# A change to a kernel

A Trainium2 kernel in raw Bass. Each change is traced through the code before it is run; then its result is given, and at the end why.

## The inputs

The reference program's inputs, by name, type and shape:

~~~text
L0_attn_x: float32 [4, 2048, 512]
L0_attn_ln_g: float32 [512]
L0_attn_ln_b: float32 [512]
L0_attn_W_qkv: float32 [512, 1536]
L0_attn_b_qkv: float32 [1536]
L0_attn_W_gate: float32 [512, 512]
L0_attn_b_gate: float32 [512]
L0_attn_W_proj: float32 [512, 512]
L0_attn_b_proj: float32 [512]
L0_ffn_U1: float32 [512, 128]
L0_ffn_V1: float32 [128, 2048]
L0_ffn_b1: float32 [2048]
L0_ffn_U2: float32 [2048, 128]
L0_ffn_V2: float32 [128, 512]
L0_ffn_b2: float32 [512]
~~~

## The kernel

This version passes the check below. Parts that the changes do not touch are left out, as marked.

~~~python
import concourse.bass as bass
from concourse import mybir
from contextlib import ExitStack
F32 = mybir.dt.float32
F32R = mybir.dt.float32r
ALU = mybir.AluOpType
ACT = mybir.ActivationFunctionType
AX = mybir.AxisListType
P = 128
BATCHES = 4
SEQ = 2048
DM = 512
HEAD = 32
DFF = 2048
RANK = 128
KT = DM // P
HPG = P // HEAD
FT = DFF // P
PAIRS = FT // 2
CHUNKS = BATCHES * SEQ // P
POSITIONS = SEQ // P
GROUP = 2 * P
GROUPS = CHUNKS // 2
EPS = 1e-5
NH = DM // HEAD
class Chunk:
    def __init__(self, p, off):
        self.p, self.off = p, off
        self.slot = off % 4
        self.half = off % 2
        m = 4 * p + off if isinstance(p, int) else None
        self.exists = m is None or 0 <= m < CHUNKS
        self.first = m is not None and m < BATCHES
        self.row = (p + off // 4) * P
    def done(self, per=1, i=1):
        return self.p * (4 * per) + (per * self.off + i)
    def dmas(self):
        return self.p * 16 + 16 * (self.off // 4 + 1)
    def turned(self):
        return self.dmas() - (16 if self.slot == 0 else 0)
class Group:
    def __init__(self, p, off):
        self.p, self.off = p, off
        g = 2 * p + off if isinstance(p, int) else None
        self.exists = g is None or 0 <= g < GROUPS
    def done(self, per=1, i=1):
        return self.p * (2 * per) + (per * self.off + i)
    def chunk(self, a):
        return Chunk(self.p, 2 * self.off + a)
def wait(eng, sem, value):
    if isinstance(value, int) and value <= 0:
        return
    eng.wait_ge(sem, value)
def is_last(p):
    return isinstance(p, int) and p == POSITIONS
def steps(step):
    for p in range(POSITIONS + 1):
        for b in range(BATCHES):
            step(p, b)
def block_kernel(nc, x, ln_g, ln_b, w_qkv, b_qkv, w_gate, b_gate, w_proj, b_proj,
                 u1, v1, b1, u2, v2, b2, x_turned, out, carry_dram, rows_dram):
    ctx = ExitStack()
    with ctx:
        def sb(name, shape, dt=F32):
            return ctx.enter_context(nc.sbuf_tensor(name, shape, dt))
        def sb_over(name, over, shape, dt):
            with nc.sbuf_tensor(name, shape, F32) as first:
                pass
            return first, sb(over, shape, dt)
        def sem(name):
            return ctx.enter_context(nc.semaphore(name))
        wx_hi, wx_lo = sb("wx_hi", [P, KT, 4, DM], F32R), sb("wx_lo", [P, KT, 4, DM], F32R)
        wp_hi, wp_lo = sb("wp_hi", [P, KT, DM], F32R), sb("wp_lo", [P, KT, DM], F32R)
        u1_hi, u1_lo = sb("u1_hi", [P, KT, RANK], F32R), sb("u1_lo", [P, KT, RANK], F32R)
# ... lines 75 to 77 left out
        GATE, KEY, QUERY, VALUE = range(4)
# ... lines 79 to 91 left out
        zs = sb("zs", [P, DM])
        gate = sb("gate", [P, DM])
        keys = sb("keys", [P, 2, DM])
        values = sb("values", [P, 2, DM])
        queries = sb("queries", [P, DM])
        key_hi, key_lo = sb("key_hi", [P, DM], F32R), sb("key_lo", [P, DM], F32R)
# ... lines 98 to 109 left out
        x1t_hi, x1t_lo = sb("x1t_hi", [P, KT, GROUP], F32R), sb("x1t_lo", [P, KT, GROUP], F32R)
        pt_hi, pt_lo = sb("pt_hi", [P, GROUP], F32R), sb("pt_lo", [P, GROUP], F32R)
        qt_hi, qt_lo = pt_hi, pt_lo
        SLOTS = 4
# ... lines 114 to 116 left out
        def bank(name):
            return ctx.enter_context(nc.psum_tensor(name, [P, DM], F32))
        scores = ctx.enter_context(nc.psum_tensor("scores", [P, HPG * DM], F32))
        ps_t, ps_c, ps_d, ps_b = (scores[:, j * DM:(j + 1) * DM] for j in range(HPG))
# ... lines 121 to 123 left out
        ps_h = [bank("ps_h0"), bank("ps_h1")]
        ps_q = bank("ps_q")
        def state_of(c, turn=0):
            return state[:, (4 * c.p + c.off + BATCHES * (turn - 1)) % (BATCHES + 1), :, :]
        def state_cols(c):
            return ps_q[:, GROUP + c.half * KT * HEAD:GROUP + (c.half + 1) * KT * HEAD]
# ... lines 130 to 150 left out
        tiles = [(wg_v[k, :, :], wx_hi[:, k, GATE, :], wx_lo[:, k, GATE, :], None, None) for k in range(KT)]
        for group, third in ((KEY, 1), (QUERY, 0), (VALUE, 2)):
# ... lines 153 to 168 left out
        FIRST = 4 * KT
        early_tiles = range(FIRST, FIRST + 3)
        late_tiles = [range(FIRST + 3, FIRST + 9), range(FIRST + 9, FIRST + 12), range(FIRST + 12, len(tiles))]
        RING = 6
# ... lines 173 to 176 left out
        def stage_of(t):
            return t if t < FIRST else t % RING
        def stage(t):
            return stages[stage_of(t)]
        turned_tiles = range(FIRST, FIRST + KT)
        def tile_landed(eng, t):
            here = [u for u in range(t + 1) if stage_of(u) == stage_of(t)]
            eng.wait_ge(stage_in[stage_of(t)], sum(16 * KT if u in turned_tiles else 16 for u in here))
        with_bias = [t for t, tile in enumerate(tiles) if tile[4] is not None]
        bias_order = [KEY, QUERY, VALUE]
# ... lines 187 to 189 left out
        def _(sp):
            def load_x(c):
                if not c.exists:
                    return
                wait(sp, s["x1_steps"], Chunk(c.p, c.off - 4).done(3, 1))
                sp.dma_start(xs[:, c.slot, :], x[c.slot, bass.ds(c.row, P), :]).then_inc(x_in[c.slot], 16)
                if c.p or c.off:
                    wait(sp, s["zt_ready"], Chunk(c.p, c.off - 2).done())
                    sp.dma_start(xt[:, c.half, :, :].rearrange(flat), x_turned[c.slot, c.row // P, :, :])\
                        .then_inc(xt_in[c.slot], 16)
            def means_out(c):
                if c.exists:
                    sp.wait_ge(s["x_stats"], c.done(2, 2))
                    sp.dma_start(rows_dram[c.slot, :].rearrange("(t a) -> t a", a=1), small[:, c.slot, 2:3])\
                        .then_inc(rows_out[c.slot], 16)
            def means_in(c):
                if c.exists:
                    sp.wait_ge(rows_out[c.slot], c.turned())
                    wait(sp, s["z_ready"], Chunk(c.p, c.off - 2).done())
                    sp.dma_start(rows[:, c.half, :],
                                 rows_dram[c.slot, :].rearrange("(a t) -> a t", a=1).broadcast_to([P, P]))\
                        .then_inc(rows_in[c.slot], 16)
            def store(c):
                sp.wait_ge(s["result_ready"], c.done())
                sp.dma_start(out[c.slot, bass.ds(c.row, P), :], x1s[:, c.slot, :]).then_inc(stored[c.slot], 16)
# ... lines 215 to 219 left out
            def load_tiles(ts):
                for t in ts:
                    src, slot = tiles[t][0], stage(t)
                    if t >= FIRST:
                        before = t % RING if t < FIRST + RING else t - RING
                        sp.wait_ge(s["stage_lo"], before + 1)
                        used = sum(w <= before for w in with_bias)
                        if used:
# ... lines 228 to 233 left out
                    dst = slot if len(src.shape) == 2 else slot.rearrange("p (k n) -> p k n", k=src.shape[1])
                    sp.dma_start(dst, src).then_inc(stage_in[stage_of(t)], 16)
            load_x(Chunk(0, 0))
            load_tiles(range(2 * KT))
# ... lines 238 to 269 left out
        def _(pool):
            E = nc.gpsimd
# ... lines 272 to 285 left out
            def tiny(out_, a, b, op, sem_):
                E.tensor_tensor(out_, a, b, op).then_inc(sem_, 1)
            def small_stats(c):
# ... lines 289 to 291 left out
                pool.wait_ge(s["x_stats"], c.done(2, 2))
                wait(pool, s["value_ready"], Chunk(c.p, c.off - 4).done())
                tiny(r[:, 0:1], var, eps_col[:, :], ALU.add, done)
                pool.wait_ge(done, c.done(5, 1))
# ... lines 296 to 301 left out
            def center(c):
                if not c.exists:
                    return
                mine = xt[:, c.half, :, :]
                pool.wait_ge(xt_in[c.slot], c.turned())
                pool.wait_ge(rows_in[c.slot], c.turned())
                E.tensor_tensor(mine, mine, rows[:, c.half, :].unsqueeze(1).broadcast_to([P, KT, P]),
                                ALU.subtract).then_inc(s["z_ready"], 1)
            def add_bias(c):
                if c.exists:
                    pool.wait_ge(s["x_stats"], c.done(2, 1))
                    if not (c.p or c.off):
                        pool.wait_ge(s["z_ready"], c.done())
                    E.tensor_tensor(xs[:, c.slot, :], xs[:, c.slot, :], bias_proj[:, :], ALU.add)\
                        .then_inc(s["xb_ready"], 1)
# ... lines 317 to 320 left out
            def h_tail(g, i):
                pool.wait_ge(s["h_hi_ready"], g.done(PAIRS, i + 1))
                E.tensor_tensor(h_lo[:, i % SLOTS, :], h_full[:, i % SLOTS, :], h_hi[:, i % SLOTS, :].bitcast(F32),
                                ALU.subtract).then_inc(s["h_lo_ready"], 1)
            def step(p, b):
                n, c, d = Chunk(p, b), Chunk(p, b - 1), Chunk(p, b - 2)
                ffn = Group(p, (b - 3) // 2) if b % 2 else Group(p, (b - 4) // 2)
                pairs = range(4) if b % 2 else range(4, 8)
                if d.exists:
                    pool.wait_ge(s["z1_ready"], d.done())
                    E.tensor_tensor(x1s[:, d.slot, :], x1s[:, d.slot, :], bias_out[:, :], ALU.add)\
                        .then_inc(s["x1b_ready"], 1)
                add_bias(n)
                if n.exists:
                    eps_wide = eps_col[:, :].broadcast_to([P, DM])
                    pool.wait_ge(s["key_steps"], n.done(3, 3))
                    E.tensor_tensor(keys[:, n.half, :], keys[:, n.half, :], eps_wide, ALU.add)\
                        .then_inc(s["key_ready"], 1)
                if n.exists:
                    pool.wait_ge(s["key_hi_ready"], n.done())
                    E.tensor_tensor(key_lo[:, :], keys[:, n.half, :], key_hi[:, :].bitcast(F32),
                                    ALU.subtract).then_inc(s["key_lo_ready"], 1)
                center(Chunk(p, b + 1))
                if ffn.exists and not is_last(p):
# ... lines 345 to 348 left out
                if c.exists:
                    pool.wait_ge(s["x1_steps"], c.done(3, 3))
                    wait(pool, s["z1_ready"], d.done())
                    tiny(small1[:, 0:1], moments1[:, 1:2], eps_col[:, :], ALU.add, s["x1_small"])
                    pool.wait_ge(s["x1_small"], c.done(2, 1))
# ... lines 354 to 357 left out
        def _(act):
            E = nc.scalar
            act.dma_start(bias[:, GATE, :], b_gate.rearrange("(a n) -> a n", a=1).broadcast_to([P, DM]))\
                .then_inc(s["gate_bias"], 16)
            act.wait_ge(s["vectors_turned"], 1)
            E.activation(cols[:, :], ps_q[:, 0:FT + 2 * KT], ACT.Copy).then_inc(s["cols_ready"], 1)
            act.wait_ge(s["cols_ready"], 1)
            def z_head(c):
                if c.exists:
                    if c.p or c.off:
                        act.wait_ge(s["z_ready"], c.done())
                        act.wait_ge(s["value_done"], Chunk(c.p, c.off - 1).done())
                        turned = xt[:, c.half, :, :].rearrange(flat)
                    else:
                        act.wait_ge(s["tz_done"], c.done())
                        turned = ps_t[:, :]
                    E.activation(zt_hi[:, :, :].rearrange(flat), turned, ACT.Copy).then_inc(s["zt_hi_ready"], 1)
            def tile_heads(ts):
                for t in ts:
                    _, hi, _, k, _ = tiles[t]
                    tile_landed(act, t)
                    scale = 1.0 if k is None else g_cols[:, k:k + 1]
                    E.activation(hi, stage(t), ACT.Copy, scale=scale).then_inc(s["stage_hi"], 1)
            tile_heads(range(KT))
            z_head(Chunk(0, 0))
# ... lines 383 to 390 left out
            act.dma_start(bias_out[:, :], b2.rearrange("(a n) -> a n", a=1).broadcast_to([P, DM]))\
                .then_inc(s["late_biases"], 16)
            def gelu(g, i):
                act.wait_ge(s["h_done"], g.done(PAIRS, i + 1))
                for a in range(2):
                    last = E.activation(h_full[:, i % SLOTS, a * GROUP:(a + 1) * GROUP],
                                        ps_h[i % 2][:, a * GROUP:(a + 1) * GROUP], ACT.Gelu_apprx_tanh,
                                        bias=b1_cols[:, 2 * i + a:2 * i + a + 1])
                last.then_inc(s["h_full_ready"], 1)
            def step(p, b):
                n, c, d = Chunk(p, b), Chunk(p, b - 1), Chunk(p, b - 2)
                ffn = Group(p, (b - 3) // 2) if b % 2 else Group(p, (b - 4) // 2)
                pairs = range(4) if b % 2 else range(4, 8)
                if c.exists:
                    act.wait_ge(s["tq_done"], c.done())
                    E.activation(query_t[:, :, :].rearrange(flat), ps_t[:, :], ACT.Copy)\
                        .then_inc(s["query_t_ready"], 1)
                if n.exists:
                    act.wait_ge(s["gate_evac"], n.done())
                    E.activation(gate[:, :], gate[:, :], ACT.Sigmoid, accum_out=gate_sum[:, :])\
                        .then_inc(s["gate_sig"], 1)
                if isinstance(p, int) and 4 * p + b == 0:
                    tile_heads(early_tiles)
                if d.exists:
                    act.wait_ge(s["tx_done"], d.done())
                    E.activation(x1t_hi[:, :, d.half * P:(d.half + 1) * P],
                                 ps_t[:, :].rearrange("p (k n) -> p k n", k=KT), ACT.Copy)\
                        .then_inc(s["x1t_hi_ready"], 1)
                if b % 2 and ffn.exists:
                    act.wait_ge(s["p_done"], ffn.done())
                    E.activation(pt_hi[:, :], ps_h[1][:, 0:GROUP], ACT.Copy).then_inc(s["pt_hi_ready"], 1)
                if ffn.exists and b % 2 == 0:
                    gelu(ffn, pairs[0])
                if n.exists:
                    act.wait_ge(s["key_ready"], n.done())
                    E.activation(key_hi[:, :], keys[:, n.half, :], ACT.Copy).then_inc(s["key_hi_ready"], 1)
                if ffn.exists:
                    gelu(ffn, pairs[0 if b % 2 else 1])
                if c.exists:
                    act.wait_ge(s["ot_done"], c.done())
                    E.activation(ot_hi[:, :, :], out_cols, ACT.Copy)\
                        .then_inc(s["ot_hi_ready"], 1)
                if n.exists:
                    act.wait_ge(s["tk_done"], n.done())
                    E.activation(key_t[:, :, :].rearrange(flat), ps_a[:, :], ACT.Copy)\
                        .then_inc(s["key_t_ready"], 1)
                z_head(Chunk(p, b + 1))
                if ffn.exists:
                    if b % 2:
                        gelu(ffn, pairs[1])
                    gelu(ffn, pairs[2])
                    gelu(ffn, pairs[3])
                    if b % 2 == 0:
                        act.wait_ge(s["qacc_done"], ffn.done())
                        E.activation(qt_hi[:, :], ps_q[:, 0:GROUP], ACT.Copy).then_inc(s["qt_hi_ready"], 1)
                if isinstance(p, int) and 4 * p + b < 3:
                    tile_heads(late_tiles[b])
            steps(step)
        @block.vector
        def _(dve):
            E = nc.vector
            def x_stats_wait(c):
                if c.exists:
                    dve.wait_ge(x_in[c.slot], c.dmas())
                    before = Chunk(c.p, c.off - 4)
                    wait(dve, s["x_small"], before.done(5, 5))
                    if before.exists:
                        wait(dve, rows_out[c.slot], before.turned())
            def x_stats(c):
                if c.exists:
                    E.bn_stats(stats[:, c.slot, :], xs[:, c.slot, :]).then_inc(s["x_stats"], 1)
            def x_moments(c):
                if c.exists:
                    E.bn_aggr(small[:, c.slot, 2:4], stats[:, c.slot, :]).then_inc(s["x_stats"], 1)
            E.memset(state[:, :, :, :].rearrange("p b k n -> p (b k n)"), 0.0).then_inc(s["state_zero"], 1)
            def first_stats(m):
                x_stats_wait(Chunk(0, m))
                x_stats(Chunk(0, m))
                dve.wait_ge(s["x_stats"], 2 * m + 1)
                x_moments(Chunk(0, m))
            first_stats(0)
            dve.wait_ge(s["x_stats"], 2)
            E.tensor_scalar(zs[:, :], xs[:, 0, :], small[:, 0, 2:3], None, ALU.subtract).then_inc(s["z_ready"], 1)
            dve.wait_ge(s["cols_ready"], 1)
            def z_tail(c):
                if c.exists:
                    dve.wait_ge(s["zt_hi_ready"], c.done())
                    turned = xt[:, c.half, :, :].rearrange(flat) if c.p or c.off else ps_t[:, :]
                    E.tensor_tensor(zt_lo[:, :, :].rearrange(flat), turned,
                                    zt_hi[:, :, :].rearrange(flat).bitcast(F32), ALU.subtract)\
                        .then_inc(s["zt_ready"], 1)
            def tile_tails(ts):
                for t in ts:
                    _, hi, lo, k, _ = tiles[t]
                    dve.wait_ge(s["stage_hi"], t + 1)
                    if k is None:
                        E.tensor_tensor(lo, stage(t), hi.bitcast(F32), ALU.subtract)\
                            .then_inc(s["stage_lo"], 1)
                    else:
                        E.scalar_tensor_tensor(out=lo, in0=stage(t), scalar=g_cols[:, k:k + 1],
                                               in1=hi.bitcast(F32), op0=ALU.mult, op1=ALU.subtract)\
                            .then_inc(s["stage_lo"], 1)
            tile_tails(range(KT))
            z_tail(Chunk(0, 0))
            tile_tails(range(KT, 10))
            first_stats(1)
            tile_tails(range(10, FIRST))
            def add_rows(i):
                dve.wait_ge(s["biases"], 16 * 3)
                dve.wait_ge(s["stage_bias"], KT * (i + 1))
                mine = bias[:, bias_order[i], :]
                E.tensor_tensor(mine, bias_banks[i][:, :], mine, ALU.add).then_inc(s["bias_ready"], 1)
                dve.wait_ge(s["bias_ready"], i + 1)
            def squared_relu(n, done, chain, ps, group, dst, between=lambda: None):
                dve.wait_ge(done, n.done())
                E.scalar_tensor_tensor(out=dst, in0=ps[:, :], scalar=small[:, n.slot, 4:5],
                                       in1=bias[:, group, :], op0=ALU.mult, op1=ALU.add).then_inc(chain, 1)
                dve.wait_ge(chain, n.done(3, 1))
                E.scalar_tensor_tensor(out=dst, in0=dst, scalar=gate_scale[:, 1:2], in1=gate[:, :],
                                       op0=ALU.mult, op1=ALU.mult).then_inc(chain, 1)
                between()
                dve.wait_ge(chain, n.done(3, 2))
                E.scalar_tensor_tensor(out=dst, in0=dst, scalar=0.0, in1=dst, op0=ALU.max, op1=ALU.mult)\
                    .then_inc(chain, 1)
            def h_head(g, i, tail=False):
                dve.wait_ge(s["h_full_ready"], g.done(PAIRS, i + 1))
                E.tensor_copy(h_hi[:, i % SLOTS, :], h_full[:, i % SLOTS, :]).then_inc(s["h_hi_ready"], 1)
                if tail:
                    dve.wait_ge(s["h_hi_ready"], g.done(PAIRS, i + 1))
                    dve.wait_ge(s["h_lo_ready"], g.done(PAIRS, i))
                    E.tensor_tensor(h_lo[:, i % SLOTS, :], h_full[:, i % SLOTS, :], h_hi[:, i % SLOTS, :].bitcast(F32),
                                    ALU.subtract).then_inc(s["h_lo_ready"], 1)
            def step(p, b):
                n, c, d = Chunk(p, b), Chunk(p, b - 1), Chunk(p, b - 2)
                ffn = Group(p, (b - 3) // 2) if b % 2 else Group(p, (b - 4) // 2)
                pairs = range(4) if b % 2 else range(4, 8)
                finishing = is_last(p)
                def x1t_tail():
                    if d.exists:
                        dve.wait_ge(s["x1t_hi_ready"], d.done())
                        part = slice(d.half * P, (d.half + 1) * P)
                        E.tensor_tensor(x1t_lo[:, :, part], ps_t[:, :].rearrange("p (k n) -> p k n", k=KT),
                                        x1t_hi[:, :, part].bitcast(F32), ALU.subtract).then_inc(s["x1t_ready"], 1)
                if n.exists:
                    dve.wait_ge(s["gate_done"], n.done())
                    if not c.exists:
                        dve.wait_ge(s["gate_bias"], 16)
                    dve.wait_ge(s["x_small"], n.done(5, 2))
                    E.scalar_tensor_tensor(out=gate[:, :], in0=ps_a[:, :], scalar=small[:, n.slot, 1:2],
                                           in1=bias[:, GATE, :], op0=ALU.mult, op1=ALU.add)\
                        .then_inc(s["gate_evac"], 1)
                    dve.wait_ge(s["gate_sig"], n.done())
                    E.tensor_scalar(gate_scale[:, 0:1], gate_sum[:, :], 1.0 / DM, EPS, ALU.mult, ALU.add)\
                        .then_inc(s["gate_scale_ready"], 1)
                    dve.wait_ge(s["gate_scale_ready"], n.done(2, 1))
                    E.reciprocal(gate_scale[:, 1:2], gate_scale[:, 0:1]).then_inc(s["gate_scale_ready"], 1)
                    dve.wait_ge(s["gate_scale_ready"], n.done(2, 2))
                    dve.wait_ge(s["x_small"], n.done(5, 5))
                    if not c.exists:
                        add_rows(0)
                    squared_relu(n, s["key_done"], s["key_steps"], ps_b, KEY, keys[:, n.half, :],
                                 x1t_tail)
                else:
                    x1t_tail()
                if b % 2:
                    g = Group(p, (b - 5) // 2)
                    for a in range(2):
                        if g.exists:
                            r = g.chunk(a)
                            ps = (ps_c, ps_d)[a]
                            dve.wait_ge(s["result_done"], g.done(2, a + 1))
                            dve.wait_ge(s["x1b_ready"], r.done())
                            E.tensor_tensor(x1s[:, r.slot, :], ps[:, :], x1s[:, r.slot, :], ALU.add)\
                                .then_inc(s["result_ready"], 1)
                if n.exists:
                    if c.exists:
                        dve.wait_ge(s["tq_done"], c.done())
                    else:
                        add_rows(1)
                    squared_relu(n, s["query_done"], s["query_steps"], ps_a, QUERY, queries[:, :])
                if b % 2 and ffn.exists:
                    dve.wait_ge(s["pt_hi_ready"], ffn.done())
                    E.tensor_tensor(pt_lo[:, :], ps_h[1][:, 0:GROUP], pt_hi[:, :].bitcast(F32), ALU.subtract)\
                        .then_inc(s["pt_ready"], 1)
                if c.exists:
                    dve.wait_ge(s["scores_done"], c.done())
                    blocks = HPG * KT
                    E.tensor_tensor(probs[:, :, :].rearrange("p j (k t) -> p (j k) t", k=KT),
                                    scores[:, :].rearrange("p (g t) -> p g t", g=blocks),
                                    causal.unsqueeze(1).broadcast_to([P, blocks, P]), ALU.mult)\
                        .then_inc(s["probs_ready"], 1)
                if ffn.exists:
                    h_head(ffn, pairs[0], finishing)
                    if b % 2 == 0:
                        h_head(ffn, pairs[1], finishing)
                if n.exists:
                    if not c.exists:
                        add_rows(2)
                    dve.wait_ge(s["value_done"], n.done())
                    E.scalar_tensor_tensor(out=values[:, n.half, :], in0=ps_a[:, :],
                                           scalar=small[:, n.slot, 4:5], in1=bias[:, VALUE, :],
                                           op0=ALU.mult, op1=ALU.add).then_inc(s["value_ready"], 1)
                if isinstance(p, int) and 4 * p + b == 0:
                    tile_tails(early_tiles)
                ahead = Chunk(p, b + 2)
                x_stats_wait(ahead)
                x_stats(ahead)
                if ahead.exists:
                    dve.wait_ge(s["x_stats"], ahead.done(2, 1))
                x_moments(ahead)
                if c.exists:
                    dve.wait_ge(s["state_done"], c.done())
                    E.tensor_tensor(state_of(c, 1).rearrange(flat), state_cols(c), state_of(c).rearrange(flat),
                                    ALU.add).then_inc(s["state_ready"], 1)
                if c.exists:
                    dve.wait_ge(s["ot_hi_ready"], c.done())
                    E.tensor_tensor(ot_lo[:, :, :], out_cols, ot_hi[:, :, :].bitcast(F32), ALU.subtract)\
                        .then_inc(s["ot_ready"], 1)
                z_tail(Chunk(p, b + 1))
                if ffn.exists:
                    if b % 2:
                        h_head(ffn, pairs[1], finishing)
                    h_head(ffn, pairs[2], finishing)
                    h_head(ffn, pairs[3], finishing)
                if n.exists:
                    den_steps = s["den_steps"]
                    dve.wait_ge(s["sums_done"], n.done())
                    if c.exists:
                        dve.wait_ge(carry_out[c.slot], c.dmas())
                    if n.first:
                        E.tensor_copy(key_sums[:, :], ps_a[:, :]).then_inc(den_steps, 1)
                    else:
                        dve.wait_ge(s["carry_in"], Chunk(n.p, n.off - 4).done(16, 16))
                        E.tensor_tensor(key_sums[:, :], ps_a[:, :], key_sums[:, :], ALU.add).then_inc(den_steps, 1)
# ... lines 625 to 631 left out
                    dve.wait_ge(den_steps, n.done(6, 3))
                    E.tensor_scalar(den[:, 1, :], den[:, 0, :], EPS, None, ALU.add).then_inc(den_steps, 1)
                    dve.wait_ge(den_steps, n.done(6, 4))
                    E.reciprocal(den[:, 2, :], den[:, 1, :]).then_inc(den_steps, 1)
# ... lines 636 to 640 left out
                if c.exists:
# ... lines 642 to 650 left out
                    dve.wait_ge(s["x1_steps"], c.done(3, 2))
                    wait(dve, s["x1_small"], d.done(2, 2))
                    E.bn_aggr(moments1[:, :], stats1[:, :]).then_inc(s["x1_steps"], 1)
                    dve.wait_ge(s["x1_small"], c.done(2, 2))
                    if d.exists:
                        dve.wait_ge(s["tx_done"], d.done())
                    elif not c.p and not c.off:
                        dve.wait_ge(s["tz_done"], 1)
                    E.tensor_scalar(zs[:, :], x1s[:, c.slot, :], moments1[:, 0:1], small1[:, 1:2],
                                    ALU.subtract, ALU.mult).then_inc(s["z1_ready"], 1)
                if ffn.exists and b % 2 == 0:
                    dve.wait_ge(s["qt_hi_ready"], ffn.done())
# ... lines 663 to 668 left out
        def _(pe):
            E = nc.tensor
            def product(ps, weights, moving, start=True, stop=True):
                last = len(weights) - 1
                for i, ((wh, wl), (mh, ml)) in enumerate(zip(weights, moving)):
                    E.matmul(ps, wh, mh, start=start and i == 0, stop=False)
                    E.matmul(ps, wh, ml, start=False, stop=False)
                    mm = E.matmul(ps, wl, mh, start=False, stop=stop and i == last)
                return mm
            def transpose4(src, done, ps=ps_t):
                for k in range(KT):
                    mm = E.transpose(ps[:, k * P:(k + 1) * P], src[:, k * P:(k + 1) * P], ident[:, :])
                mm.then_inc(done, 1)
            def project(group, ps, done):
                product(ps[:, :], [(zt_hi[:, k, :], zt_lo[:, k, :]) for k in range(KT)],
                        [(wx_hi[:, k, group, :], wx_lo[:, k, group, :]) for k in range(KT)]).then_inc(done, 1)
            pe.wait_ge(s["vectors"], 48)
            pe.wait_ge(s["consts_pool"], 7)
            rows = FT + 2 * KT
            E.transpose(ps_q[:, 0:rows], vector_rows, ident[0:rows, 0:rows]).then_inc(s["vectors_turned"], 1)
            def bias_products(i):
                if i == 0:
                    pe.wait_ge(s["wide"], KT)
                for t in with_bias[KT * i:KT * (i + 1)]:
                    k = tiles[t][3]
                    tile_landed(pe, t)
                    E.matmul(bias_banks[i][:, :], lnb_wide[:, k, :], stage(t), start=k == 0, stop=k == KT - 1)\
                        .then_inc(s["stage_bias"], 1)
            pe.wait_ge(s["z_ready"], 1)
            transpose4(zs, s["tz_done"])
            def h_pair(g, i):
                if i == 0:
                    pe.wait_ge(s["pt_ready"], g.done())
                if i >= 2:
                    pe.wait_ge(s["h_full_ready"], g.done(PAIRS, i - 1))
                else:
                    wait(pe, s["h_full_ready"], Group(g.p, g.off - 1).done(PAIRS, PAIRS - 1 + i))
                for a in range(2):
                    j = 2 * i + a
                    mm = product(ps_h[i % 2][:, a * GROUP:(a + 1) * GROUP], [(v1_hi[:, j, :], v1_lo[:, j, :])],
                                 [(pt_hi[:, :], pt_lo[:, :])])
                mm.then_inc(s["h_done"], 1)
            def q_pair(g, i):
                pe.wait_ge(s["h_lo_ready"], g.done(PAIRS, i + 1))
                if i == 0:
                    wait(pe, s["qt_ready"], Group(g.p, g.off - 1).done())
                cols = [slice(a * GROUP, (a + 1) * GROUP) for a in range(2)]
                mm = product(ps_q[:, 0:GROUP], [(u2_hi[:, 2 * i + a, :], u2_lo[:, 2 * i + a, :]) for a in range(2)],
                             [(h_hi[:, i % SLOTS, q], h_lo[:, i % SLOTS, q]) for q in cols],
                             start=i == 0, stop=i == PAIRS - 1)
                if i == PAIRS - 1:
                    mm.then_inc(s["qacc_done"], 1)
            def step(p, b):
# ... lines 722 to 725 left out
                if n.exists:
# ... lines 727 to 729 left out
                    else:
                        pe.wait_ge(s["stage_lo"], KT)
                    project(GATE, ps_a, s["gate_done"])
                    if not c.exists:
                        bias_products(0)
                        pe.wait_ge(s["stage_lo"], 2 * KT)
                if c.exists:
                    pe.wait_ge(s["den_steps"], c.done(6, 6))
                    if d.exists:
                        pe.wait_ge(s["probs_ready"], d.done())
                    transpose4(queries, s["tq_done"])
                if n.exists:
                    if d.exists:
                        pe.wait_ge(s["x1_steps"], d.done(3, 1))
                    project(KEY, ps_b, s["key_done"])
                    if not c.exists:
                        bias_products(1)
                        pe.wait_ge(s["stage_lo"], 3 * KT)
                if d.exists:
                    pe.wait_ge(s["z1_ready"], d.done())
                    if c.exists:
                        pe.wait_ge(s["query_t_ready"], c.done())
                    else:
                        pe.wait_ge(s["probs_ready"], d.done())
                    transpose4(zs, s["tx_done"])
                if result is not None and result.exists:
                    pe.wait_ge(s["qt_ready"], result.done())
                    for a in range(2):
                        cols = slice(a * P, (a + 1) * P)
                        ps = (ps_c, ps_d)[a]
                        product(ps[:, :], [(qt_hi[:, cols], qt_lo[:, cols])], [(v2_hi[:, :], v2_lo[:, :])])\
                            .then_inc(s["result_done"], 1)
                if n.exists:
                    pe.wait_ge(s["gate_evac"], n.done())
                    project(QUERY, ps_a, s["query_done"])
                if b % 2 and ffn.exists:
                    if isinstance(p, int) and p == 0:
                        pe.wait_ge(s["stage_lo"], len(tiles))
                    pe.wait_ge(s["x1t_ready"], d.done())
                    wait(pe, s["h_full_ready"], Group(ffn.p, ffn.off - 1).done(PAIRS, PAIRS))
                    product(ps_h[1][:, 0:GROUP], [(u1_hi[:, k, :], u1_lo[:, k, :]) for k in range(KT)],
                            [(x1t_hi[:, k, :], x1t_lo[:, k, :]) for k in range(KT)]).then_inc(s["p_done"], 1)
                if ffn.exists and b % 2 == 0:
                    h_pair(ffn, pairs[0])
                    h_pair(ffn, pairs[1])
                if c.exists:
                    if n.exists:
                        pe.wait_ge(s["key_steps"], n.done(3, 1))
                    elif d.exists:
                        pe.wait_ge(s["x1_steps"], d.done(3, 1))
                    pe.wait_ge(s["key_t_ready"], c.done())
                    pe.wait_ge(s["query_t_ready"], c.done())
                    if d.exists:
                        pe.wait_ge(s["x1t_ready"], d.done())
                    if result is not None and result.exists:
                        pe.wait_ge(s["result_ready"], result.chunk(1).done())
                    for ft in range(KT):
                        for j in range(HPG):
                            rows = slice(HEAD * j, HEAD * (j + 1))
                            mm = E.matmul(ps_scores[j][:, ft * P:(ft + 1) * P], key_t[rows, ft, :],
                                          query_t[rows, ft, :], start=True, stop=True,
                                          tile_position=(HEAD * j, 0))
                    mm.then_inc(s["scores_done"], 1)
                if ffn.exists and b % 2:
                    h_pair(ffn, pairs[0])
                if n.exists:
                    if not c.exists:
                        bias_products(2)
                        pe.wait_ge(s["stage_lo"], FIRST)
                    pe.wait_ge(s["query_steps"], n.done(3, 1))
                    project(VALUE, ps_a, s["value_done"])
                if c.exists:
                    pe.wait_ge(s["value_ready"], c.done())
                    for ft in range(KT):
                        for j in range(HPG):
                            cols = slice(ft * P + HEAD * j, ft * P + HEAD * (j + 1))
                            mm = E.matmul(state_cols(c)[HEAD * j:HEAD * (j + 1), ft * HEAD:(ft + 1) * HEAD],
                                          keys[:, c.half, cols], values[:, c.half, cols],
                                          start=ft == 0 and (b % 2 == 1 or not ffn.exists), stop=True,
                                          tile_position=(0, HEAD * j), skip_group_check=True)
                    mm.then_inc(s["state_done"], 1)
                    pe.wait_ge(s["probs_ready"], c.done())
                    if not c.first:
                        pe.wait_ge(s["state_ready"], Chunk(c.p, c.off - 4).done())
# ... lines 814 to 819 left out
                    for j in range(HPG):
                        for ft in range(KT):
                            h = ft * HPG + j
                            mm = E.matmul(ps_scores[j][ft * HEAD:(ft + 1) * HEAD, 0:P],
                                          values[:, c.half, h * HEAD:(h + 1) * HEAD],
                                          probs[:, j, ft * P:(ft + 1) * P],
                                          start=c.first, stop=True,
                                          tile_position=(0, HEAD * ft), skip_group_check=True)
                    mm.then_inc(s["ot_done"], 1)
                if n.exists:
                    pe.wait_ge(s["value_ready"], n.done())
                    pe.wait_ge(s["key_ready"], n.done())
                    transpose4(keys[:, n.half, :], s["tk_done"], ps_a)
                if ffn.exists:
                    h_pair(ffn, pairs[1 if b % 2 else 2])
                if n.exists:
                    pe.wait_ge(s["key_t_ready"], n.done())
                    pe.wait_ge(s["key_lo_ready"], n.done())
                    E.matmul(ps_a[:, :], causal_r[:, :], key_hi[:, :], start=True, stop=False)
                    E.matmul(ps_a[:, :], causal_r[:, :], key_lo[:, :], start=False, stop=True)\
                        .then_inc(s["sums_done"], 1)
                if ffn.exists:
                    if b % 2:
                        h_pair(ffn, pairs[2])
                    h_pair(ffn, pairs[3])
                if c.exists:
                    if c.first:
                        pe.wait_ge(s["stage_lo"], FIRST + KT)
                    pe.wait_ge(s["ot_ready"], c.done())
                    product(ps_b[:, :], [(ot_hi[:, k, :], ot_lo[:, k, :]) for k in range(KT)],
                            [(wp_hi[:, k, :], wp_lo[:, k, :]) for k in range(KT)]).then_inc(s["y_done"], 1)
                if ffn.exists:
                    if c.exists:
# ... lines 853 to 856 left out
_INS = ['L0_attn_x', 'L0_attn_ln_g', 'L0_attn_ln_b', 'L0_attn_W_qkv', 'L0_attn_b_qkv', 'L0_attn_W_gate',
        'L0_attn_b_gate', 'L0_attn_W_proj', 'L0_attn_b_proj', 'L0_ffn_U1', 'L0_ffn_V1', 'L0_ffn_b1',
        'L0_ffn_U2', 'L0_ffn_V2', 'L0_ffn_b2']
def kernel(**inputs):
# ... lines 861 to 866 left out
    for name in _INS:
        a = _np.ascontiguousarray(inputs[name])
        arrays[name] = a
        args.append(nc.dram_tensor(name, a.shape, _mybir.dt.from_np(a.dtype), kind="ExternalInput").ap())
    x = arrays["L0_attn_x"].reshape(BATCHES, POSITIONS, P, KT, P)
    arrays["x_turned"] = _np.ascontiguousarray(x.transpose(0, 1, 4, 3, 2)).reshape(BATCHES, POSITIONS, P, DM)
    args.append(nc.dram_tensor("x_turned", (BATCHES, POSITIONS, P, DM), _mybir.dt.float32, kind="ExternalInput").ap())
    out = nc.dram_tensor("out", (BATCHES, SEQ, DM), _mybir.dt.float32, kind="ExternalOutput").ap()
    carry_dram = nc.dram_tensor("carry_rows", (BATCHES, DM), _mybir.dt.float32, kind="Internal").ap()
    rows_dram = nc.dram_tensor("turned_rows", (BATCHES, P), _mybir.dt.float32, kind="Internal").ap()
# ... lines 877 to 880 left out
~~~

## The check

Each version is built for the chip and then run in the instruction-level simulator with its race detector on. The run must end, and the outputs must be finite and agree with the reference within bounds. A version can fail by a data race, a semaphore race, a deadlock, NaN or inf, wrong values, a read of memory that it has not written, or a refusal by the build. The simulator fills memory that was never written with NaN and refuses most reads of bytes that still belong to an earlier tile.

## Change 1, to the kernel above

~~~diff
--- before.py
+++ after.py
@@ -411,21 +411,19 @@
                         .then_inc(s["gate_sig"], 1)
                 if isinstance(p, int) and 4 * p + b == 0:
                     tile_heads(early_tiles)
+                if n.exists:
+                    act.wait_ge(s["key_ready"], n.done())
+                    E.activation(key_hi[:, :], keys[:, n.half, :], ACT.Copy).then_inc(s["key_hi_ready"], 1)
                 if d.exists:
                     act.wait_ge(s["tx_done"], d.done())
                     E.activation(x1t_hi[:, :, d.half * P:(d.half + 1) * P],
-                                 ps_t[:, :].rearrange("p (k n) -> p k n", k=KT), ACT.Copy)\
+                                 ps_h[0][:, :].rearrange("p (k n) -> p k n", k=KT), ACT.Copy)\
                         .then_inc(s["x1t_hi_ready"], 1)
                 if b % 2 and ffn.exists:
                     act.wait_ge(s["p_done"], ffn.done())
                     E.activation(pt_hi[:, :], ps_h[1][:, 0:GROUP], ACT.Copy).then_inc(s["pt_hi_ready"], 1)
                 if ffn.exists and b % 2 == 0:
                     gelu(ffn, pairs[0])
-                if n.exists:
-                    act.wait_ge(s["key_ready"], n.done())
-                    E.activation(key_hi[:, :], keys[:, n.half, :], ACT.Copy).then_inc(s["key_hi_ready"], 1)
-                if ffn.exists:
-                    gelu(ffn, pairs[0 if b % 2 else 1])
                 if c.exists:
                     act.wait_ge(s["ot_done"], c.done())
                     E.activation(ot_hi[:, :, :], out_cols, ACT.Copy)\
@@ -434,6 +432,8 @@
                     act.wait_ge(s["tk_done"], n.done())
                     E.activation(key_t[:, :, :].rearrange(flat), ps_a[:, :], ACT.Copy)\
                         .then_inc(s["key_t_ready"], 1)
+                if ffn.exists:
+                    gelu(ffn, pairs[0 if b % 2 else 1])
                 z_head(Chunk(p, b + 1))
                 if ffn.exists:
                     if b % 2:
@@ -501,14 +501,13 @@
                 mine = bias[:, bias_order[i], :]
                 E.tensor_tensor(mine, bias_banks[i][:, :], mine, ALU.add).then_inc(s["bias_ready"], 1)
                 dve.wait_ge(s["bias_ready"], i + 1)
-            def squared_relu(n, done, chain, ps, group, dst, between=lambda: None):
+            def squared_relu(n, done, chain, ps, group, dst):
                 dve.wait_ge(done, n.done())
                 E.scalar_tensor_tensor(out=dst, in0=ps[:, :], scalar=small[:, n.slot, 4:5],
                                        in1=bias[:, group, :], op0=ALU.mult, op1=ALU.add).then_inc(chain, 1)
                 dve.wait_ge(chain, n.done(3, 1))
                 E.scalar_tensor_tensor(out=dst, in0=dst, scalar=gate_scale[:, 1:2], in1=gate[:, :],
                                        op0=ALU.mult, op1=ALU.mult).then_inc(chain, 1)
-                between()
                 dve.wait_ge(chain, n.done(3, 2))
                 E.scalar_tensor_tensor(out=dst, in0=dst, scalar=0.0, in1=dst, op0=ALU.max, op1=ALU.mult)\
                     .then_inc(chain, 1)
@@ -525,12 +524,6 @@
                 ffn = Group(p, (b - 3) // 2) if b % 2 else Group(p, (b - 4) // 2)
                 pairs = range(4) if b % 2 else range(4, 8)
                 finishing = is_last(p)
-                def x1t_tail():
-                    if d.exists:
-                        dve.wait_ge(s["x1t_hi_ready"], d.done())
-                        part = slice(d.half * P, (d.half + 1) * P)
-                        E.tensor_tensor(x1t_lo[:, :, part], ps_t[:, :].rearrange("p (k n) -> p k n", k=KT),
-                                        x1t_hi[:, :, part].bitcast(F32), ALU.subtract).then_inc(s["x1t_ready"], 1)
                 if n.exists:
                     dve.wait_ge(s["gate_done"], n.done())
                     if not c.exists:
@@ -548,10 +541,7 @@
                     dve.wait_ge(s["x_small"], n.done(5, 5))
                     if not c.exists:
                         add_rows(0)
-                    squared_relu(n, s["key_done"], s["key_steps"], ps_b, KEY, keys[:, n.half, :],
-                                 x1t_tail)
-                else:
-                    x1t_tail()
+                    squared_relu(n, s["key_done"], s["key_steps"], ps_b, KEY, keys[:, n.half, :])
                 if b % 2:
                     g = Group(p, (b - 5) // 2)
                     for a in range(2):
@@ -568,10 +558,11 @@
                     else:
                         add_rows(1)
                     squared_relu(n, s["query_done"], s["query_steps"], ps_a, QUERY, queries[:, :])
-                if b % 2 and ffn.exists:
-                    dve.wait_ge(s["pt_hi_ready"], ffn.done())
-                    E.tensor_tensor(pt_lo[:, :], ps_h[1][:, 0:GROUP], pt_hi[:, :].bitcast(F32), ALU.subtract)\
-                        .then_inc(s["pt_ready"], 1)
+                if d.exists:
+                    dve.wait_ge(s["x1t_hi_ready"], d.done())
+                    part = slice(d.half * P, (d.half + 1) * P)
+                    E.tensor_tensor(x1t_lo[:, :, part], ps_h[0][:, :].rearrange("p (k n) -> p k n", k=KT),
+                                    x1t_hi[:, :, part].bitcast(F32), ALU.subtract).then_inc(s["x1t_ready"], 1)
                 if c.exists:
                     dve.wait_ge(s["scores_done"], c.done())
                     blocks = HPG * KT
@@ -579,10 +570,6 @@
                                     scores[:, :].rearrange("p (g t) -> p g t", g=blocks),
                                     causal.unsqueeze(1).broadcast_to([P, blocks, P]), ALU.mult)\
                         .then_inc(s["probs_ready"], 1)
-                if ffn.exists:
-                    h_head(ffn, pairs[0], finishing)
-                    if b % 2 == 0:
-                        h_head(ffn, pairs[1], finishing)
                 if n.exists:
                     if not c.exists:
                         add_rows(2)
@@ -598,6 +585,12 @@
                 if ahead.exists:
                     dve.wait_ge(s["x_stats"], ahead.done(2, 1))
                 x_moments(ahead)
+                if b % 2 and ffn.exists:
+                    dve.wait_ge(s["pt_hi_ready"], ffn.done())
+                    E.tensor_tensor(pt_lo[:, :], ps_h[1][:, 0:GROUP], pt_hi[:, :].bitcast(F32), ALU.subtract)\
+                        .then_inc(s["pt_ready"], 1)
+                if ffn.exists and b % 2 == 0:
+                    h_head(ffn, pairs[0], finishing)
                 if c.exists:
                     dve.wait_ge(s["state_done"], c.done())
                     E.tensor_tensor(state_of(c, 1).rearrange(flat), state_cols(c), state_of(c).rearrange(flat),
@@ -609,7 +602,8 @@
                 z_tail(Chunk(p, b + 1))
                 if ffn.exists:
                     if b % 2:
-                        h_head(ffn, pairs[1], finishing)
+                        h_head(ffn, pairs[0], finishing)
+                    h_head(ffn, pairs[1], finishing)
                     h_head(ffn, pairs[2], finishing)
                     h_head(ffn, pairs[3], finishing)
                 if n.exists:
@@ -745,13 +739,6 @@
                     if not c.exists:
                         bias_products(1)
                         pe.wait_ge(s["stage_lo"], 3 * KT)
-                if d.exists:
-                    pe.wait_ge(s["z1_ready"], d.done())
-                    if c.exists:
-                        pe.wait_ge(s["query_t_ready"], c.done())
-                    else:
-                        pe.wait_ge(s["probs_ready"], d.done())
-                    transpose4(zs, s["tx_done"])
                 if result is not None and result.exists:
                     pe.wait_ge(s["qt_ready"], result.done())
                     for a in range(2):
@@ -762,16 +749,6 @@
                 if n.exists:
                     pe.wait_ge(s["gate_evac"], n.done())
                     project(QUERY, ps_a, s["query_done"])
-                if b % 2 and ffn.exists:
-                    if isinstance(p, int) and p == 0:
-                        pe.wait_ge(s["stage_lo"], len(tiles))
-                    pe.wait_ge(s["x1t_ready"], d.done())
-                    wait(pe, s["h_full_ready"], Group(ffn.p, ffn.off - 1).done(PAIRS, PAIRS))
-                    product(ps_h[1][:, 0:GROUP], [(u1_hi[:, k, :], u1_lo[:, k, :]) for k in range(KT)],
-                            [(x1t_hi[:, k, :], x1t_lo[:, k, :]) for k in range(KT)]).then_inc(s["p_done"], 1)
-                if ffn.exists and b % 2 == 0:
-                    h_pair(ffn, pairs[0])
-                    h_pair(ffn, pairs[1])
                 if c.exists:
                     if n.exists:
                         pe.wait_ge(s["key_steps"], n.done(3, 1))
@@ -779,8 +756,6 @@
                         pe.wait_ge(s["x1_steps"], d.done(3, 1))
                     pe.wait_ge(s["key_t_ready"], c.done())
                     pe.wait_ge(s["query_t_ready"], c.done())
-                    if d.exists:
-                        pe.wait_ge(s["x1t_ready"], d.done())
                     if result is not None and result.exists:
                         pe.wait_ge(s["result_ready"], result.chunk(1).done())
                     for ft in range(KT):
@@ -790,14 +765,30 @@
                                           query_t[rows, ft, :], start=True, stop=True,
                                           tile_position=(HEAD * j, 0))
                     mm.then_inc(s["scores_done"], 1)
-                if ffn.exists and b % 2:
-                    h_pair(ffn, pairs[0])
+                if d.exists:
+                    pe.wait_ge(s["z1_ready"], d.done())
+                    if b % 2:
+                        wait(pe, s["h_full_ready"], Group(ffn.p, ffn.off - 1).done(PAIRS, PAIRS - 1))
+                    elif ffn.exists:
+                        pe.wait_ge(s["h_full_ready"], ffn.done(PAIRS, 3))
+                    transpose4(zs, s["tx_done"], ps_h[0])
                 if n.exists:
                     if not c.exists:
                         bias_products(2)
                         pe.wait_ge(s["stage_lo"], FIRST)
                     pe.wait_ge(s["query_steps"], n.done(3, 1))
                     project(VALUE, ps_a, s["value_done"])
+                if b % 2 and ffn.exists:
+                    if isinstance(p, int) and p == 0:
+                        pe.wait_ge(s["stage_lo"], len(tiles))
+                    pe.wait_ge(s["x1t_ready"], d.done())
+                    wait(pe, s["h_full_ready"], Group(ffn.p, ffn.off - 1).done(PAIRS, PAIRS))
+                    product(ps_h[1][:, 0:GROUP], [(u1_hi[:, k, :], u1_lo[:, k, :]) for k in range(KT)],
+                            [(x1t_hi[:, k, :], x1t_lo[:, k, :]) for k in range(KT)]).then_inc(s["p_done"], 1)
+                if ffn.exists and b % 2 == 0:
+                    if d.exists:
+                        pe.wait_ge(s["x1t_ready"], d.done())
+                    h_pair(ffn, pairs[0])
                 if c.exists:
                     pe.wait_ge(s["value_ready"], c.done())
                     for ft in range(KT):
@@ -831,7 +822,9 @@
                     pe.wait_ge(s["key_ready"], n.done())
                     transpose4(keys[:, n.half, :], s["tk_done"], ps_a)
                 if ffn.exists:
-                    h_pair(ffn, pairs[1 if b % 2 else 2])
+                    if b % 2:
+                        h_pair(ffn, pairs[0])
+                    h_pair(ffn, pairs[1])
                 if n.exists:
                     pe.wait_ge(s["key_t_ready"], n.done())
                     pe.wait_ge(s["key_lo_ready"], n.done())
@@ -839,8 +832,7 @@
                     E.matmul(ps_a[:, :], causal_r[:, :], key_lo[:, :], start=False, stop=True)\
                         .then_inc(s["sums_done"], 1)
                 if ffn.exists:
-                    if b % 2:
-                        h_pair(ffn, pairs[2])
+                    h_pair(ffn, pairs[2])
                     h_pair(ffn, pairs[3])
                 if c.exists:
                     if c.first:
~~~

### Trace

1. Hunks, in order.
 - ACT: the `key_hi` copy moves ahead of the `x1t_hi` copy. The `x1t_hi` copy now reads `ps_h[0]`, not `ps_t`. The middle `gelu` moves after the `key_t` copy.
 - DVE: `between` and `x1t_tail` are removed. The `x1t_lo` subtract now sits after the query chain and reads `ps_h[0]`. `pt_lo` moves after `x_moments`. `h_head` of pairs[0] comes after that in even steps, and after `z_tail` in odd ones; pairs[1] comes after `z_tail` in both.
 - PE: `transpose4(zs, s["tx_done"], ps_h[0])` comes after the scores. The U1 product and the even `h_pair(ffn, pairs[0])` come after VALUE. The odd pairs[0] and pairs[1] come after `tk_done`, pairs[2] and [3] after the sums. The scores lose their wait on `x1t_ready`.

2. Is each pair still issued once and in order? PE odd issues 0, then 1, then 2 and 3. PE even issues 4 after VALUE, 5 after the key transposes, then 6 and 7. ACT odd runs gelu 0 in the middle, then 1, 2, 3; even runs 4, 5, 6, 7. DVE odd runs h_head 0, 1, 2, 3; even runs 4 early, then 5, 6, 7. All counts stay monotone, matching `g.done(PAIRS, i + 1)`.

3. Is `ps_h[0]` free when the transposes write it?
 - Odd step: the last even-index pair of the earlier group is i=6. The wait is `Group(ffn.p, ffn.off - 1).done(PAIRS, PAIRS - 1)`. At (1,1), ffn is Group(1,-1), number 1, and the previous group 0 gives 7, the increment of gelu 6. That fits.
 - Even step: at (1,0), ffn is Group(1,-2), number 0. The last use was pair 2, and `ffn.done(PAIRS, 3)` = 3 is gelu 2. Pair 3 lives in `ps_h[1]`.

4. Is `ps_h[0]` overwritten before x1t has been read?
 - In even steps `pe.wait_ge(s["x1t_ready"], d.done())` precedes `h_pair(ffn, pairs[0])`. `x1t_ready` follows `x1t_hi_ready` on DVE, so both readers are finished.
 - In odd steps the U1 product carries the same wait and precedes pair 0.
 - The exception is (0,2): d = Chunk 0 exists, but Group(0,-1) does not. The next writer is the transpose at (0,3), whose h_full wait is -8+7 = -1 and is skipped. Its `z1_ready` wait for chunk 1 is met by DVE's z1 op in step (0,2), behind the x1t subtract of chunk 0. DVE is strict FIFO, as the Trainium skill's TensorE page says, and the next op starts only when the pipe is empty. The z1 op also waits on the chain through Pool. The ACT read is older than that subtract. No overlap is left there.

5. `ps_h[1]`: U1 writes it after the previous group's count 8. ACT then reads it, DVE reads it and posts `pt_ready`. Pair 0 waits on `pt_ready`, so pair 1 behind it is safe. Pair 5 in an even step waits for 4, gelu 3.

6. Does the lost `x1t_ready` wait before the scores expose `ps_t`? The only writer into `ps_t` ahead of the scores is now the query transpose. Its ACT reader is covered by `query_t_ready`. `ps_b` is covered by `key_steps` (3,1), or by `x1_steps` of d when n is absent; `ps_c` and `ps_d` by `result_ready`. The query transpose into `ps_t` still waits `den_steps` of c, which DVE posts after `ot_lo`, and `probs_ready` of d. Nothing else used the lost wait.

7. SBUF reuse.
 - `x1t_hi` and `x1t_lo` are written after `tx_done`. The previous U1 reader is older on PE, and matmuls complete in program order. U1 waits on the odd d, whose count covers half 0 too.
 - `zs` is rewritten after `tx_done` of d. `key_hi` is rewritten after `key_ready` of n, which needs `key_done` of n; that product is behind the previous sums on PE.
 - `qt_hi` is `pt_hi`. The result product, the last reader of qt, is before U1 on PE, so `p_done` covers it. Pairs 4 to 7 read pt before `qacc_done`.
 - `h_full` and `h_hi` slots: gelu 4 needs `h_done` 5. Whether the q_pairs of the step before come first hangs on lines 853 to 856, left out; they are unchanged, and the moved pairs stay in their own steps.

8. Can an odd step close a cycle? Take (1,3). PE runs GATE, tq, KEY, result, QUERY, scores, tx, VALUE, U1.
 - DVE's key chain needs gate_sig and `key_done`; ACT's new early `key_ready` wait needs that chain and Pool, neither of which needs tx.
 - `x1t_hi` follows tx, DVE x1t follows the query chain, so U1 proceeds. `p_done` lets ACT write pt_hi. DVE passes scores, value and stats, then posts pt.
 - PE goes state, ot, tk, pair 0. ACT's `ot_done` and `tk_done` both precede gelu 0. The sums need `key_t_ready`, placed before gelu 0. Pair 2 needs gelu 0; pair 3 needs gelu 1, behind z_head, whose `value_done` was posted and whose z_ready comes from Pool ahead of its h_tail work.
 - DVE's h_head 0 is after `ot_ready`, so y is not blocked. It closes without a loop.

9. Even step (1,0): pair 4 needs x1t and gelu 2, both available. gelu 4 comes before `ot_done` on ACT, and pair 4 is before ot on PE. DVE h_head 4 needs only gelu 4. Pair 6 needs gelu 4, pair 7 needs gelu 5, which sits after key_t and before z_head; pair 5 precedes it. No cycle.

10. Ends. At (0,0) and (0,1) no d exists. At (16,0) n is absent, c=63, d=62: the scores wait on `x1_steps` of d, posted in the step before. At (16,1) d=63 and ffn=31; the DVE results need only `result_done`. At (16,2) d is Chunk 64, absent, so the x1t waits vanish on all engines and pairs 4 to 7 run. At (16,3) neither ffn nor d exists. The finishing `h_head` waits `h_lo_ready` at i, posted by the previous pair's tail.

11. Values and legality. The transpose fills 512 fp32, one bank. The zero region of a `first_mm` is that bank, as the Trainium skill's PSUM page says; nothing is accumulating in `ps_h[0]` at that point, since each h product closes at once. The open sum in `ps_q` and its state matmuls keep their order. `bias_banks` is defined in left-out lines, but its reads are in step (0,0) on DVE, before the `z1_ready` of chunk 0 that the first new transpose awaits.

12. Forecast: no fault was found. The riskiest new access is the transpose into `ps_h[0]`, closed by `h_full_ready` 7 or 3 before it and `x1t_ready` after it, with (0,3) resting on `z1_ready` and DVE order. Residual risk lies in unseen waits.

Verdict before the run: it passes the check (chance of passing: 88 in 100).

### Result

The version passed the check.

## Why change 1 passed

A near version deadlocked:

~~~text
DeadlockException: Deadlock detected!
simulate(): machine quiescent with 15 timeline(s) still parked — deadlock:
  Core 0: PE is stuck at I-24832 (EventSemaphore, just before kernel.py:668): x1t_ready (Sem153) is 64 and must be >= 65. Everything found on this core that adds to it has run; DVE I-10322 (TensorTensor, 
~~~

From that version to this one:

~~~diff
--- before.py
+++ after.py
@@ -787,5 +787,6 @@
                             [(x1t_hi[:, k, :], x1t_lo[:, k, :]) for k in range(KT)]).then_inc(s["p_done"], 1)
                 if ffn.exists and b % 2 == 0:
-                    pe.wait_ge(s["x1t_ready"], d.done())
+                    if d.exists:
+                        pe.wait_ge(s["x1t_ready"], d.done())
                     h_pair(ffn, pairs[0])
                 if c.exists:
~~~

The easiest place to break is the last position, p = 16. At step (16,2), `ffn` is Group(16,-1), number 31, so it exists and pairs 4 to 7 must run. But `d` is Chunk(16,0), m = 64, which fails `0 <= m < CHUNKS`. Its `d.done()` is still 16·4 + 1 = 65.

The change puts a wait on `x1t_ready` before `h_pair(ffn, pairs[0])`, so that the h product cannot overwrite `ps_h[0]` before the x1t readers finish. The DVE subtract that increments `x1t_ready` sits under `if d.exists:` and runs for chunks 0 to 63, hence 64 times. The passing version guards the PE wait with the same `if d.exists:`, so nothing is awaited at (16,2).

The near version lacked that guard. Its message says that PE needs `x1t_ready` >= 65, that the semaphore is 64, and that everything found on the core that adds to it has run. DVE I-10322 (TensorTensor) is likely the last x1t subtract. The deciding rule comes from the code and the message: a wait must be issued only where the increments it counts are made.

Elsewhere `ps_h[0]` is kept right by the `h_full_ready` counts of 7 at (1,1) and 3 at (1,0) before the transpose, and by `x1t_ready` before the next h product.

On a chip. No chip run of this version is shown, and a pass in the simulator leaves that open.

The trace in hindsight. The forecast was right. Step 10 decided it: Chunk 64 is absent at (16,2), so the x1t waits vanish while pairs 4 to 7 run. Steps 3 and 4 gave the bank's order.

Step 10 is false in "the DVE results need only `result_done`": the code also waits `x1b_ready` for each chunk; at (16,1) these are chunks 60 and 61.

Step 4 is false in "the next op starts only when the pipe is empty": the Trainium skill's VectorE page says an op that is not held starts earlier. The semaphore chain before `z1_ready` does not rest on it.

Step 7 left the q_pair order to left-out lines, and step 12 left unseen waits open. The pass settles both for the simulator only.

To carry over. When a wait is added to a pipelined step whose two stages end at different steps, compute its value in the drain steps and check that it is reached there; if it is not, guard the wait by the same existence test as its increment, not only by that of the work it protects.
